# Query projection moved to split float32r products, and the weight-split work on the Vector engine interleaved with the linear-attention query loop

A Trainium2 kernel in raw Bass, reviewed for correctness before it was run.

## The reference

~~~python
import numpy as np
import jax
import jax.numpy as jnp
def _softmax(x, axis=-1):
    return jax.nn.softmax(x, axis=axis)
def _gelu(x):
    return jax.nn.gelu(x, approximate=True)
def _silu(x):
    return jax.nn.silu(x)
def _sigmoid(x):
    return jax.nn.sigmoid(x)
def _layernorm(x, axis=-1, eps=1e-05):
    m = jnp.mean(x, axis=axis, keepdims=True)
    v = jnp.var(x, axis=axis, keepdims=True)
    return (x - m) / jnp.sqrt(v + eps)
def _scatter_add(tgt, idx, src, axis=0):
    return tgt.at[idx].add(src)
def _segment_sum(src, seg, n):
    return jax.ops.segment_sum(src, seg, n)
kernel_name = 'mk_perceiver_d1_seqx_r2_7542b3'
def setup_inputs(seed: int=0):
    np.random.seed(seed)
    _w = jnp.asarray
    def _rec_inputs():
        import jax
        import jax.numpy as jnp
        _rk = jax.random.key(seed)
        x = -0.0002928 + 1 * jax.random.normal(jax.random.fold_in(_rk, 1), (2, 512, 512), jnp.float32)
        _lenS = 512 - jax.random.randint(jax.random.fold_in(_rk, 7), (2,), 0, max(1, 512 // 4) + 1, jnp.int32)
        _lenS2 = 8192 - jax.random.randint(jax.random.fold_in(_rk, 8), (2,), 0, max(1, 8192 // 4) + 1, jnp.int32)
        _ctx_1024P = jax.random.normal(jax.random.fold_in(_rk, 11), (2, 16, 512), jnp.float32)
        _ctx_1024c = jax.random.dirichlet(jax.random.fold_in(_rk, 511), 0.3 * jnp.ones((16,), jnp.float32), (2, 8192))
        _ctx_1024t = jnp.einsum('bsk,bkd->bsd', _ctx_1024c, _ctx_1024P)
        _ctx_1024t = _ctx_1024t * jax.lax.rsqrt(jnp.mean(jnp.square(_ctx_1024t)) + 1e-12) * 0.953939
        ctx_1024 = -1.39393e-06 + 0.999914 * (_ctx_1024t + 0.3 * jax.random.normal(jax.random.fold_in(_rk, 611), (2, 8192, 512), jnp.float32))
        return (x, ctx_1024)
    x, ctx_1024 = _rec_inputs()
    def _L0_xattn_setup():
        import jax, jax.numpy as jnp
        import numpy as np
        D_MODEL = 512
        N_HEAD = 16
        D_HEAD = D_MODEL // N_HEAD
        key = jax.random.key(seed)
        ks = jax.random.split(key, 6)
        B, L, M = (2, 1024, 1024)
        q = jax.random.normal(ks[0], (B, L, D_MODEL), dtype=jnp.float32)
        kv = jax.random.normal(ks[1], (B, L, D_MODEL), dtype=jnp.float32)
        mem = jax.random.normal(ks[2], (B, M, D_MODEL), dtype=jnp.float32)
        s = 1.0 / np.sqrt(D_MODEL)
        w_q = jax.random.normal(ks[3], (D_MODEL, D_MODEL), dtype=jnp.float32) * s
        w_kv = jax.random.normal(ks[4], (D_MODEL, 2 * D_HEAD), dtype=jnp.float32) * s
        w_concat = jax.random.normal(ks[5], (D_MODEL, D_MODEL), dtype=jnp.float32) * s
        return {'q': q, 'kv': kv, 'mem': mem, 'w_q': w_q, 'w_kv': w_kv, 'w_concat': w_concat}
    _L0_xattn_all = _L0_xattn_setup()
    _L0_xattn_in = {k: v for k, v in _L0_xattn_all.items() if k in ('w_q', 'w_kv', 'w_concat')}
    del _L0_xattn_all
    def _L0_attn_setup():
        import jax, jax.numpy as jnp
        import numpy as np
        B, N, C, H = (4, 4096, 512, 16)
        D = C // H
        key = jax.random.key(seed)
        k1, k2, k3 = jax.random.split(key, 3)
        scale_in = 1.0 / np.sqrt(C)
        return {'x': jax.random.normal(k1, (B, N, C), dtype=jnp.float32), 'w_qkv': jax.random.normal(k2, (C, 3 * C), dtype=jnp.float32) * scale_in, 'b_qkv': jnp.zeros((3 * C,), dtype=jnp.float32), 'w_proj': jax.random.normal(k3, (C, C), dtype=jnp.float32) * scale_in, 'b_proj': jnp.zeros((C,), dtype=jnp.float32)}
    _L0_attn_all = _L0_attn_setup()
    _L0_attn_in = {k: v for k, v in _L0_attn_all.items() if k in ('w_qkv', 'b_qkv', 'w_proj', 'b_proj')}
    del _L0_attn_all
    def _L0_ffn_setup():
        import jax, jax.numpy as jnp
        import numpy as np
        B, N, D, E, R, K = (4, 1024, 512, 8, 128, 2)
        key = jax.random.key(seed)
        ks = jax.random.split(key, 5)
        scale = 0.02
        return {'x': jax.random.normal(ks[0], (B, N, D), dtype=jnp.float32), 'gate_w': jax.random.normal(ks[1], (D, E), dtype=jnp.float32) * scale, 'Wu': jax.random.normal(ks[2], (E, D, R), dtype=jnp.float32) * scale, 'Wv': jax.random.normal(ks[3], (E, D, R), dtype=jnp.float32) * scale, 'Wo': jax.random.normal(ks[4], (E, R, D), dtype=jnp.float32) * scale}
    _L0_ffn_all = _L0_ffn_setup()
    _L0_ffn_in = {k: v for k, v in _L0_ffn_all.items() if k in ('gate_w', 'Wu', 'Wv', 'Wo')}
    del _L0_ffn_all
    return {'x': x, 'ctx_1024': ctx_1024, 'L0_xattn_w_q': _L0_xattn_in['w_q'], 'L0_xattn_w_kv': _L0_xattn_in['w_kv'], 'L0_xattn_w_concat': _L0_xattn_in['w_concat'], 'L0_attn_w_qkv': _L0_attn_in['w_qkv'], 'L0_attn_b_qkv': _L0_attn_in['b_qkv'], 'L0_attn_w_proj': _L0_attn_in['w_proj'], 'L0_attn_b_proj': _L0_attn_in['b_proj'], 'L0_ffn_gate_w': _L0_ffn_in['gate_w'], 'L0_ffn_Wu': _L0_ffn_in['Wu'], 'L0_ffn_Wv': _L0_ffn_in['Wv'], 'L0_ffn_Wo': _L0_ffn_in['Wo']}
def reference(x, ctx_1024, L0_xattn_w_q, L0_xattn_w_kv, L0_xattn_w_concat, L0_attn_w_qkv, L0_attn_b_qkv, L0_attn_w_proj, L0_attn_b_proj, L0_ffn_gate_w, L0_ffn_Wu, L0_ffn_Wv, L0_ffn_Wo):
    import jax
    import jax.numpy as jnp
    def _L0_xattn_ref(q, kv, mem, w_q, w_kv, w_concat):
        import jax, jax.numpy as jnp
        import numpy as np
        D_MODEL = 512
        N_HEAD = 16
        D_HEAD = D_MODEL // N_HEAD
        B, L, D = q.shape
        c = jnp.concatenate([mem, kv], axis=1)
        qh = (q @ w_q).reshape(B, L, N_HEAD, D_HEAD).transpose(0, 2, 1, 3)
        kvp = c @ w_kv
        k, v = (kvp[..., :D_HEAD], kvp[..., D_HEAD:])
        attn_score = jnp.einsum('bhid,bjd->bhij', qh, k) / np.sqrt(D_HEAD)
        attn_prob = jax.nn.softmax(attn_score, axis=-1)
        out = jnp.einsum('bhij,bjd->bhid', attn_prob, v)
        out = out.transpose(0, 2, 1, 3).reshape(B, L, D)
        return out @ w_concat
    def _L0_attn_ref(x, w_qkv, b_qkv, w_proj, b_proj):
        import jax, jax.numpy as jnp
        import numpy as np
        B, N, C, H = (4, 4096, 512, 16)
        D = C // H
        Bx, Nx, Cx = x.shape
        qkv = x @ w_qkv + b_qkv
        qkv = qkv.reshape(Bx, Nx, 3, H, D)
        qkv = jnp.transpose(qkv, (2, 0, 3, 1, 4))
        q, k, v = (qkv[0], qkv[1], qkv[2])
        q = jax.nn.elu(q) + 1.0
        k = jax.nn.elu(k) + 1.0
        kv = jnp.einsum('bhnd,bhne->bhde', k, v)
        out = jnp.einsum('bhnd,bhde->bhne', q, kv)
        z = 1.0 / (jnp.einsum('bhnd,bhd->bhn', q, k.sum(axis=2)) + 1e-08)
        out = out * z[..., None]
        out = jnp.transpose(out, (0, 2, 1, 3)).reshape(Bx, Nx, Cx)
        out = out @ w_proj + b_proj
        return out
    def _L0_ffn_ref(x, gate_w, Wu, Wv, Wo):
        import jax, jax.numpy as jnp
        import numpy as np
        B, N, D, E, R, K = (4, 1024, 512, 8, 128, 2)
        logits = jnp.einsum('bnd,de->bne', x, gate_w)
        topv, topi = jax.lax.top_k(logits, K)
        w = jax.nn.softmax(topv, axis=-1)
        u = jnp.einsum('bnd,edr->bner', x, Wu)
        v = jnp.einsum('bnd,edr->bner', x, Wv)
        s = jax.nn.silu(u) * v
        Y = jnp.einsum('bner,erd->bned', s, Wo)
        y_sel = jnp.take_along_axis(Y, topi[..., None], axis=2)
        out = jnp.einsum('bnkd,bnk->bnd', y_sel, w)
        return out
    x = x + _L0_xattn_ref(_layernorm(x, axis=-1), ctx_1024, ctx_1024, L0_xattn_w_q, L0_xattn_w_kv, L0_xattn_w_concat)
    x = x + _L0_attn_ref(_layernorm(x, axis=-1), L0_attn_w_qkv, L0_attn_b_qkv, L0_attn_w_proj, L0_attn_b_proj)
    x = x + _L0_ffn_ref(_layernorm(x, axis=-1), L0_ffn_gate_w, L0_ffn_Wu, L0_ffn_Wv, L0_ffn_Wo)
    return x
_drawn_inputs = setup_inputs
def setup_inputs(seed=0):
    import zlib
    import numpy as np
    out = dict(_drawn_inputs(seed))
    spreads = {'L0_attn_b_qkv': (0.0, 0.1), 'L0_attn_b_proj': (0.0, 0.1)}
    factors = {'L0_ffn_gate_w': 4.381, 'L0_ffn_Wu': 4.048, 'L0_ffn_Wv': 3.909, 'L0_ffn_Wo': 3.856}
    for name, (base, spread) in spreads.items():
        noise = np.random.default_rng([zlib.crc32(name.encode()), seed]).standard_normal(out[name].shape)
        drawn = base * np.exp(spread * noise) if base else spread * noise
        out[name] = jnp.asarray(drawn.astype(out[name].dtype))
    for name, factor in factors.items():
        out[name] = (out[name] * factor).astype(out[name].dtype)
    return out
~~~

## The kernel before

This version passed the check below.

Parts that the change does not touch are left out, as marked.

~~~python
from contextlib import ExitStack
import concourse.bass as bass
from concourse import mybir
ALU = mybir.AluOpType
ACT = mybir.ActivationFunctionType
F32 = mybir.dt.float32
F32R = mybir.dt.float32r
F16 = mybir.dt.float16
BF16 = mybir.dt.bfloat16
I32 = mybir.dt.int32
AX = mybir.AxisListType.X
P = 128
N_BANK = 512
DH = 32
SHIFT_UNIT = 64.0
EPS_LN = 1e-5
EPS_Z = 1e-8
EXPONENT_BITS = 0x7F800000
GAP_LIMIT = 60.0
def perceiver_block(nc, x, ctx_in, w_q, w_kv, w_concat, w_qkv, b_qkv, w_proj, b_proj, gate_w, w_u, w_v, w_o, out):
    B, L, D = x.shape
    M = ctx_in.shape[1]
    H = D // DH
    E, _, R = w_u.shape
    DC = D // P
    LT = L // P
    TT = B * LT
    NG = B * M // N_BANK
    GB = NG // B
    KT = M // P
    UNITS = B * H
    STEPS = KT // 2
    NP = 8
    LEAD = 5
    SCALE = float(DH) ** -0.5
    CONSTS = 2 + 4 + 9 + E
    OC = 2 * DH + 1
    with ExitStack() as stack:
        def sb(name, shape, dt=F32):
            return stack.enter_context(nc.sbuf_tensor(name, shape, dt))
        def sem(name):
            return stack.enter_context(nc.semaphore(name))
        psum = stack.enter_context(nc.psum_tensor("psum", [P, 8, N_BANK], F32))
        resid = sb("resid", [P, TT, D])
        wkv_hi = sb("wkv_hi", [P, DC, 4 * DH], F32R)
        with ExitStack() as same:
            wkv_sb = same.enter_context(nc.sbuf_tensor("wkv_sb", [P, DC, 4, DH], F32))
# ... lines 48 to 74 left out
        with ExitStack() as same:
            arena = same.enter_context(nc.sbuf_tensor("arena", [P, 176 * 256 + 64], F32))
        def parts_of_arena(prefix, blocks, holder):
            made, at = {}, 0
            for kib, size in list(blocks.items()) + [(176.25, 0)]:
                if kib > at:
                    holder.enter_context(nc.sbuf_tensor("%s_gap%d" % (prefix, at), [P, int((kib - at) * 256)], F32))
                if size:
                    made[kib] = holder.enter_context(nc.sbuf_tensor("%s_%d" % (prefix, kib), [P, size * 256], F32R))
                at = kib + size
            return made
        with ExitStack() as same:
            context_parts = parts_of_arena("context_parts", {128: 16, 160.25: 16}, same)
        late_parts = parts_of_arena("late_parts", {0: 8, 8: 8, 16: 8, 24: 8, 32: 8, 40: 8, 48: 8, 56: 16, 72: 8, 80: 8, 88: 8,
                                                   96: 8, 104: 8, 112: 8, 120: 8, 128: 8, 160.25: 16}, stack)
        def region(kib, shape, dt=F32):
            n = 1
            for s in shape:
                n *= s
            size = 4 if dt == F32 else 2
            a = arena[:, int(kib * 256):int(kib * 256) + n * size // 4]
            if size == 2:
                a = a.bitcast(dt)
            names = "abcd"[:len(shape)]
            if len(shape) == 1:
                return a
            return a.rearrange("p (%s) -> p %s" % (" ".join(names), " ".join(names)), **dict(zip(names, shape)))
        featT = region(160.25, [DC, TT * P])
        def chunks(part, n):
            return part[:].rearrange("p (a n) -> p a n", a=n)
        kparts = region(0, [B * M], F16)
        kvT = region(32, [B * M])
        vT = [region(16, [GB // 4, N_BANK]), region(136.25, [GB // 4, N_BANK])]
        ctx_ring = region(96, [4, 4, D])
        ctxT_hi = context_parts[128][:].rearrange("p (s c n) -> p s c n", s=2, c=DC)
        ctxT_lo = context_parts[160.25][:].rearrange("p (s c n) -> p s c n", s=2, c=DC)
        xnorm = region(32, [TT, D])
        wq_sb = region(48, [DC, D])
        qT = region(144.25, [2 * DC, N_BANK])
        qparts = region(32, [UNITS, L], F16)
        prob = region(64, [NP, 2 * N_BANK])
        prob_lo = region(160.25, [NP, 2 * N_BANK], BF16)
        qhi = region(112.25, [2 * DC, N_BANK], F16)
        v_sb = region(96, [B * KT, OC], F16)
        sums = region(112.25, [UNITS, LT, OC])
        sum_rec = region(96, [UNITS, LT])
        heads = region(64, [TT, D])
        qlo = region(120.25, [2 * DC, N_BANK], F16)
# ... lines 123 to 127 left out
        wqkv_sb = [region(8 * i, [DC, D]) for i in range(3)]
        wqkv_lo = [chunks(late_parts[8 * i], DC) for i in range(3)]
        wqkv_hi = [chunks(late_parts[32 + 8 * i], DC) for i in range(3)]
        wproj_sb = region(24, [DC, D])
        wproj_lo = chunks(late_parts[24], DC)
        wproj_hi = chunks(late_parts[72], DC)
        feat_hi = chunks(late_parts[160.25], DC)
        feat_lo = chunks(late_parts[56], DC)
# ... lines 136 to 172 left out
        ffs_hi, ffs_lo = ffs[:, 0], ffs[:, 1]
        names = """x_loaded wq_loaded wkv_loaded ctx_loaded0 ctx_loaded1 ctx_loaded2 ctx_loaded3 consts_ready
            dve_link act_link bn_done std_done xn_ready xT_tp xT_copied q_mm q_copied
            ctx_tp ctxT_copied ctxT_split wkv_split ext_ready key_hi unit_rows kv_mm kv_copied stat_done kparts_ready v_scaled q_ready qparts_loaded0 qparts_loaded1 wc_loaded v_tp v_hi v_copied
            max_scores max_read shift_cols shift_tp shift_ready shift_loaded shift_final q_hi qpos_ready qneg_ready box_mm box_hi_ready box_ready box_read box_loaded gap_ready gap_count flag_ready
            scores_ready exp_done lo_ready prob_slot_free out_slot_free heads_ready sums_done
            late_loaded concat_tp concat_copied concat_mm concat_added ffnw_loaded bias_loaded
            qkv_q qkv_qexp qkv_qdone qkv_k qkv_kb qkv_kexp qkv_kdone qkv_v qkv_vdone state_mm state_done
            la_mm la_done la_tp la_copied proj_mm proj_added
            xT_split wqkv_high wqkv_split wproj_high wproj_split ffnw_high ffnw_split la_split
            gate_high gate_split logit_rows logit_rows_copied logit_tp logit_read logit_done gate_exp gate_done ffn_u ffn_v ffn_sigmoid ffn_s ffn_s_hi ffn_s_split ffn_y ffn_added out_done""".split()
        s = {n: sem(n) for n in names}
        x_loaded, wq_loaded, wkv_loaded, consts_ready = (s[n] for n in ("x_loaded", "wq_loaded", "wkv_loaded", "consts_ready"))
        ctx_loaded = [s[f"ctx_loaded{i}"] for i in range(4)]
        x_dram = x.rearrange("b (t p) d -> p (b t) d", p=P)
        out_dram = out.rearrange("b (t p) d -> p (b t) d", p=P)
        ctx_dram = ctx_in.rearrange("b m d -> (b m) d").rearrange("(g t p) d -> g p t d", p=P, t=4)
        block = stack.enter_context(nc.Block())
        @block.sync
        def _(sp):
            def load(dst, src, signal):
                return sp.dma_start(dst, src).then_inc(signal, 16)
            load(resid[:], x_dram, x_loaded)
            for c in range(4):
                load(ctx_ring[:, c], ctx_dram[c], ctx_loaded[c])
                if c == 0:
                    for i in range(4):
                        lo = 0 if i < 3 else DH
                        load(wkv_sb[:, :, i, :], w_kv.rearrange("(c p) n -> p c n", p=P)[:, :, lo:lo + DH], wkv_loaded)
                    load(wq_sb, w_q.rearrange("(c p) n -> p c n", p=P), wq_loaded)
            with sp.Fori(1, NG // 4) as i:
                for c in range(4):
                    sp.wait_ge(s["ctx_tp"], i * 8 + (2 * c - 6))
                    load(ctx_ring[:, c], ctx_dram[bass.ds(4 * i + c, 1)].rearrange("g p t d -> p (g t) d"), ctx_loaded[c])
            qv = qparts.rearrange("p (c j) l -> p c j l", j=4)
            sp.wait_ge(s["v_tp"], KT // 16)
            sp.wait_ge(s["kparts_ready"], 1)
            for b in range(B):
                sp.wait_ge(s["q_ready"], b + 1)
                cs = slice(b * DC, (b + 1) * DC)
                for j in range(4):
                    rows = slice(DH * j, DH * (j + 1))
                    load(qv[0:DH, cs, j, :], qhi[rows, cs, :], s[f"qparts_loaded{b}"])
                    load(qv[DH:2 * DH, cs, j, :], qhi[rows, cs, :], s[f"qparts_loaded{b}"])
                    load(qv[2 * DH:3 * DH, cs, j, :], qlo[rows, cs, :], s[f"qparts_loaded{b}"])
            for b in range(B):
                sp.wait_ge(s["box_ready"], b + 1)
                for c in range(DC):
                    load(qv[3 * DH:3 * DH + 1, b * DC + c], box_hi[b][0:4, c], s["box_loaded"])
                    load(qv[3 * DH + 1:3 * DH + 2, b * DC + c], box_lo[b][0:4, c], s["box_loaded"])
            sp.wait_ge(s["box_loaded"], 32 * B * DC)
            sp.wait_ge(s["flag_ready"], 1)
# ... lines 225 to 278 left out
            assert done[0] == CONSTS
            pool.wait_ge(s["v_tp"], KT // 16)
            nc.gpsimd.memset(kparts[3 * DH:3 * DH + 2, M:2 * M], SHIFT_UNIT).then_inc(s["unit_rows"], 1)
        @block.scalar
        def _(act):
            def layernorm_std(k):
                act.wait_ge(s["bn_done"], k + 1)
                nc.scalar.activation(std[:], mv[:, :, 1], ACT.Sqrt).then_inc(s["std_done"], 1)
            layernorm_std(0)
            for i in range(2 * DC):
                b, c = divmod(i, DC)
                act.wait_ge(s["xT_tp"], i + 1)
                nc.scalar.copy(featT[:, c, b * L:(b + 1) * L], psum[:, i, :]).then_inc(s["xT_copied"], 1)
            for i in range(2 * DC):
                act.wait_ge(s["q_mm"], i + 1)
                nc.scalar.copy(qT[:, i], psum[:, i, :]).then_inc(s["q_copied"], 1)
            def copy_context(c, group):
                for half in range(2):
                    act.wait_ge(s["ctx_tp"], group * 2 + (half + 1))
                    if half == 0:
                        act.wait_ge(s["kv_mm"], group + 1)
                    nc.scalar.copy(ctxT_hi[:, c % 2, 2 * half:2 * half + 2, :],
                                   psum[:, 2 * half:2 * half + 2, :]).then_inc(s["ctxT_copied"], 1)
            def copy_keys(c, group):
# ... lines 303 to 305 left out
            def some(start, size):
                return slice(start, start + size) if isinstance(start, int) else bass.ds(start, size)
            def scale_keys(b, start, size):
                keys = some(start, size)
# ... lines 310 to 353 left out
            def bound_high(b):
                act.wait_ge(s["box_mm"], (b + 1) * DC)
                if b:
                    act.wait_ge(s["q_ready"], 1)
                nc.scalar.copy(box_hi[b][0:4], psum[0:4, b * DC:(b + 1) * DC, :]).then_inc(s["box_hi_ready"], 1)
            act.wait_ge(s["ext_ready"], 1)
            queries_above(0)
# ... lines 361 to 407 left out
            for part in range(3):
                nc.scalar.copy(wqkv_hi[part], wqkv_sb[part])\
                    .then_inc(s["wqkv_high"], 1)
            nc.scalar.copy(wproj_hi, wproj_sb).then_inc(s["wproj_high"], 1)
            act.wait_ge(s["bias_loaded"], 64)
            nc.scalar.copy(gate_hi[:], gate_sb[:]).then_inc(s["gate_high"], 1)
            layernorm_std(1)
            for i in range(2 * DC):
                b, c = divmod(i, DC)
                act.wait_ge(s["xT_tp"], 2 * DC + i + 1)
                nc.scalar.copy(feat_hi[:, c, b * L:(b + 1) * L], psum[:, i, :]).then_inc(s["xT_copied"], 1)
            act.wait_ge(s["bias_loaded"], 64)
            for i in range(2 * DC):
# ... lines 421 to 435 left out
            for i in range(TT):
# ... lines 437 to 439 left out
                if i < E:
                    half, e = divmod(i, E // 2)
                    for high, loaded in ((wu_hi, wu_sb), (wv_hi, wv_sb), (wo_hi, wo_sb)):
                        nc.scalar.copy(high[half][:, e], loaded[half][:, e]).then_inc(s["ffnw_high"], 1)
            layernorm_std(2)
            for i in range(2 * DC):
                b, c = divmod(i, DC)
                act.wait_ge(s["xT_tp"], 4 * DC + i + 1)
                nc.scalar.copy(feat_hi[:, c, b * L:(b + 1) * L], psum[:, i, :]).then_inc(s["xT_copied"], 1)
            for b in range(B):
                act.wait_ge(s["logit_rows"], b + 1)
                nc.scalar.copy(lg_rows[0:E, b], psum[0:E, 6 + b, :]).then_inc(s["logit_rows_copied"], 1)
            def products_high(i):
                act.wait_ge(s["ffn_s"], i + 1)
                if i >= 2:
                    act.wait_ge(s["ffn_y"], (i - 1) * LT)
                nc.scalar.copy(ffs_hi[:, i % 2], fft[:, i % 2]).then_inc(s["ffn_s_hi"], 1)
            def sigmoid(i):
                act.wait_ge(s["ffn_u"], i + 1)
# ... lines 459 to 471 left out
        def _(dve):
# ... lines 473 to 477 left out
            def statistics(t):
                return nc.vector.bn_stats(bn6[:, t], resid[:, t])
            def layernorm(k, dst):
                link(statistics(TT - 1))
                for t in range(TT):
                    last = nc.vector.bn_aggr(mv[:, t], bn6[:, t])
                link(last)
                nc.vector.tensor_scalar(mv[:, :, 1], mv[:, :, 1], EPS_LN, None, ALU.add).then_inc(s["bn_done"], 1)
                dve.wait_ge(s["std_done"], k + 1)
                link(nc.vector.reciprocal(rstd[:], std[:]))
                for t in range(TT):
                    nc.vector.tensor_scalar(dst[:, t], resid[:, t], mv[:, t, 0:1], rstd[:, t:t + 1],
                                            ALU.subtract, ALU.mult).then_inc(s["xn_ready"], 1)
            dve.wait_ge(x_loaded, 16)
            for t in range(TT - 1):
                statistics(t)
            layernorm(0, xnorm)
            dve.wait_ge(wkv_loaded, 64)
            wkv_flat = wkv_sb[:].rearrange("p c a n -> p c (a n)")
            link(nc.vector.tensor_copy(wkv_hi[:], wkv_flat))
            nc.vector.tensor_tensor(wkv_lo[:], wkv_flat, wkv_hi[:].bitcast(F32), ALU.subtract).then_inc(s["wkv_split"], 1)
            def split_context(c, group):
                for half in range(2):
                    dve.wait_ge(s["ctxT_copied"], group * 2 + (half + 1))
                    fs = slice(2 * half, 2 * half + 2)
                    nc.vector.tensor_tensor(ctxT_lo[:, c % 2, fs, :], psum[:, fs, :], ctxT_hi[:, c % 2, fs, :].bitcast(F32),
                                            ALU.subtract).then_inc(s["ctxT_split"], 1)
            def extremes(group):
                dve.wait_ge(s["kv_copied"], group + 1)
                src = kvT[:, bass.ds(group * N_BANK, N_BANK)]
                nc.vector.tensor_reduce(kstat[:, 0, bass.ds(group, 1)], src, AX, ALU.max)
                nc.vector.tensor_reduce(kstat[:, 1, bass.ds(group, 1)], src, AX, ALU.min).then_inc(s["stat_done"], 1)
            def key_low(b, start, size, count):
                dve.wait_ge(s["key_hi"], count)
                keys = slice(start, start + size) if isinstance(start, int) else bass.ds(start, size)
                return nc.vector.scalar_tensor_tensor(kparts[DH:2 * DH, keys], kvT[DH:2 * DH, keys],
                                                      kinv[DH:2 * DH, b:b + 1], kparts[DH:2 * DH, keys],
                                                      ALU.mult, ALU.subtract)
            def box_of_keys(b):
                dve.wait_ge(s["stat_done"], GB * (b + 1))
# ... lines 518 to 579 left out
            def queries_low(b):
                cs = slice(b * DC, (b + 1) * DC)
                dve.wait_ge(s["q_hi"], b + 1)
                nc.vector.scalar_tensor_tensor(qlo[:, cs], qT[:, cs], qpow[:, b:b + 1], qhi[:, cs],
                                               ALU.mult, ALU.subtract).then_inc(s["q_ready"], 1)
            def value_low(i):
                dve.wait_ge(s["v_hi"], i + 1)
                tiles = slice(16 * i, 16 * (i + 1))
                v_of = v_sb[:, tiles].rearrange("p (j t) c -> p j t c", j=4)
                nc.vector.tensor_tensor(v_of[:, :, :, DH:2 * DH], psum[:, (i + 4) % 8, :].rearrange("p (t j d) -> p j t d", t=4, j=4),
                                        v_of[:, :, :, 0:DH], ALU.subtract).then_inc(s["v_copied"], 1)
            def bound(b):
                dve.wait_ge(s["box_hi_ready"], b + 1)
# ... lines 593 to 616 left out
            with dve.If(dve.value_load(go_general[0:1, 0:1], min_val=0, max_val=1) > 0):
# ... lines 618 to 634 left out
                nc.vector.scalar_tensor_tensor(shift_lo[:], psum[:, 0, 0:P], -1.0 / SHIFT_UNIT, shift_hi[:],
                                               ALU.mult, ALU.subtract).then_inc(s["shift_ready"], 1)
            with dve.Fori(0, UNITS * STEPS // NP) as i:
                for j in range(0, NP, 2):
# ... lines 639 to 644 left out
            nc.vector.reciprocal(sum_rec, sums[:, :, :, 2 * DH]).then_inc(s["sums_done"], 1)
            nc.vector.tensor_tensor(sums[:, :, :, 0:DH], sums[:, :, :, 0:DH], sums[:, :, :, DH:2 * DH], ALU.add)\
                .then_inc(s["sums_done"], 1)
            dve.wait_ge(s["sums_done"], 2)
# ... lines 649 to 653 left out
                        .then_inc(s["heads_ready"], 1)
            for t in range(TT):
                dve.wait_ge(s["concat_mm"], t + 1)
                nc.vector.tensor_tensor(resid[:, t], psum[:, 2 + t % 2, :], resid[:, t], ALU.add)\
                    .then_inc(s["concat_added"], 1)
                dve.wait_ge(s["concat_added"], t + 1)
                if t < TT - 1:
                    statistics(t)
            layernorm(1, xn2)
            def low_part(dst, src, high):
                return nc.vector.tensor_tensor(dst, src, high.bitcast(F32), ALU.subtract)
            def split_tokens(k):
                for i in range(2 * DC):
                    b, c = divmod(i, DC)
                    cols = slice(b * L, (b + 1) * L)
                    dve.wait_ge(s["xT_copied"], 2 * DC * k + i + 1)
                    low_part(feat_lo[:, c, cols], psum[:, i, :], feat_hi[:, c, cols]).then_inc(s["xT_split"], 1)
            def split_wqkv(part):
                dve.wait_ge(s["wqkv_high"], part + 1)
                low_part(wqkv_lo[part], wqkv_sb[part], wqkv_hi[part]).then_inc(s["wqkv_split"], 1)
            split_wqkv(0)
            split_tokens(1)
            split_wqkv(1)
            split_wqkv(2)
            dve.wait_ge(s["gate_high"], 1)
            low_part(gate_lo[:], gate_sb[:], gate_hi[:]).then_inc(s["gate_split"], 1)
            for t in range(TT):
                link(nc.vector.tensor_tensor(resid[:, t], resid[:, t], bproj_sb[:], ALU.add))
            dve.wait_ge(s["wproj_high"], 1)
            low_part(wproj_lo, wproj_sb, wproj_hi).then_inc(s["wproj_split"], 1)
            dve.wait_ge(s["bias_loaded"], 64)
            for i in range(2 * DC):
                b, c = divmod(i, DC)
                dve.wait_ge(s["qkv_qexp"], i + 1)
                link(nc.vector.tensor_scalar(elb[:, 0], psum[:, i % 2, :], bq_sb[:, c:c + 1], 0.0, ALU.add, ALU.max))
                nc.vector.scalar_tensor_tensor(qf[:, c, b * L:(b + 1) * L], ela[:, i % 2], 1.0, elb[:, 0],
                                               ALU.min, ALU.add).then_inc(s["qkv_qdone"], 1)
                dve.wait_ge(s["qkv_qdone"], i + 1)
            link(nc.vector.memset(vf[:, :, :, P:P + 1], 1.0))
            for t in range(TT):
                dve.wait_ge(s["qkv_k"], t + 1)
                nc.vector.tensor_tensor(kf[:, t], psum[:, 2 + t % 2, :], bias_kv[:, 0:D], ALU.add).then_inc(s["qkv_kb"], 1)
                dve.wait_ge(s["qkv_v"], t + 1)
                nc.vector.tensor_tensor(vf[:, t, :, 0:P], psum[:, 4 + t % 2, :].rearrange("p (c n) -> p c n", c=DC),
                                        bias_kv[:, D:2 * D].rearrange("p (c n) -> p c n", c=DC), ALU.add)\
                    .then_inc(s["qkv_vdone"], 1)
                dve.wait_ge(s["qkv_kexp"], t + 1)
                link(nc.vector.tensor_scalar(kf[:, t], kf[:, t], 0.0, None, ALU.max))
                nc.vector.scalar_tensor_tensor(kf[:, t], ela[:, t % 2], 1.0, kf[:, t], ALU.min, ALU.add)\
                    .then_inc(s["qkv_kdone"], 1)
            for i in range(2 * DC):
# ... lines 705 to 726 left out
            def split_expert(k):
                dve.wait_ge(s["ffnw_high"], 3 * (k + 1))
                half, e = divmod(k, E // 2)
                for low, loaded, high in ((wu_lo, wu_sb, wu_hi), (wv_lo, wv_sb, wv_hi), (wo_lo, wo_sb, wo_hi)):
                    last = low_part(low[half][:, e], loaded[half][:, e], high[half][:, e])
                last.then_inc(s["ffnw_split"], 1)
            for t in range(TT):
                cols = slice(t * P, (t + 1) * P)
                dve.wait_ge(s["la_copied"], t + 1)
                low_part(feat_lo[:, :, cols], psum[:, 4 + t % 2, :].rearrange("p (c q) -> p c q", c=DC), feat_hi[:, :, cols])\
                    .then_inc(s["la_split"], 1)
                if t:
                    add_projection(t - 1)
                    dve.wait_ge(s["proj_added"], t)
                    statistics(t - 1)
                if 1 <= t <= 2:
                    split_expert(t - 1)
            add_projection(TT - 1)
            dve.wait_ge(s["proj_added"], TT)
            layernorm(2, xn2)
            split_tokens(2)
            def add_experts(i):
                e, b = divmod(i, B)
                for t in range(LT):
                    k = i * LT + t
                    dve.wait_ge(s["ffn_y"], k + 1)
                    tok = b * LT + t
                    if e:
                        dve.wait_ge(s["ffn_added"], k - B * LT + 1)
                    nc.vector.scalar_tensor_tensor(resid[:, tok], psum[:, 4 + k % 4, :], gate[:, tok, e:e + 1],
                                                   resid[:, tok], ALU.mult, ALU.add).then_inc(s["ffn_added"], 1)
            def expert_products(i):
                dve.wait_ge(s["ffn_sigmoid"], i + 1)
# ... lines 760 to 765 left out
                dve.wait_ge(s["ffn_s_hi"], i + 1)
                low_part(ffs_lo[:, i % 2], fft[:, i % 2], ffs_hi[:, i % 2]).then_inc(s["ffn_s_split"], 1)
            expert_products(0)
            dve.wait_ge(consts_ready, CONSTS)
# ... lines 770 to 784 left out
            nc.vector.tensor_tensor(lg[:], lg[:], gmax[:].rearrange("p (t o) -> p t o", o=1).broadcast_to([P, TT, E]),
                                    ALU.subtract).then_inc(s["logit_done"], 1)
            dve.wait_ge(s["gate_exp"], 1)
            link(nc.vector.tensor_tensor(gate[:], ge[:], rank[:], ALU.mult))
# ... lines 789 to 797 left out
            add_experts(E * B - 1)
        @block.tensor
        def _(pe):
            def transpose_tokens(k, src):
                for i in range(2 * DC):
                    b, c = divmod(i, DC)
                    if c == 0:
                        pe.wait_ge(s["xn_ready"], k * TT + (b + 1) * LT)
                    for t in range(LT):
                        last = nc.tensor.transpose(psum[:, i, t * P:(t + 1) * P],
                                                   src[:, b * LT + t, c * P:(c + 1) * P], ident[:])
                    last.then_inc(s["xT_tp"], 1)
            pe.wait_ge(consts_ready, 2)
            transpose_tokens(0, xnorm)
            pe.wait_ge(wq_loaded, 16)
            pe.wait_ge(s["xT_copied"], 2 * DC)
            for i in range(2 * DC):
                b, m = divmod(i, DC)
                for c in range(DC):
                    last = nc.tensor.matmul(psum[:, i, :], wq_sb[:, c, m * P:(m + 1) * P],
                                            featT[:, c, b * L:(b + 1) * L], start=(c == 0), stop=(c == DC - 1))
                last.then_inc(s["q_mm"], 1)
            pe.wait_ge(s["q_copied"], 2 * DC)
            pe.wait_ge(s["wkv_split"], 1)
            pe.sem_inc(s["kv_mm"], 2)
            def transpose_context(c, loaded, copied):
                pe.wait_ge(ctx_loaded[c], loaded)
                for half in range(2):
                    if copied is not None:
                        pe.wait_ge(s["ctxT_split"], copied + half)
                    for cc in range(2):
                        for t in range(4):
                            f = 2 * half + cc
                            last = nc.tensor.transpose(psum[:, f, t * P:(t + 1) * P],
                                                       ctx_ring[:, c, t, f * P:(f + 1) * P], ident[:])
                    last.then_inc(s["ctx_tp"], 1)
            def multiply_context(c, copied, free):
# ... lines 835 to 837 left out
                products = [(w, t, f) for f in range(DC) for w, t in ((wkv_hi, ctxT_hi), (wkv_hi, ctxT_lo), (wkv_lo, ctxT_hi))]
                for n, (w, t, f) in enumerate(products):
                    last = nc.tensor.matmul(psum[:, 4 + c % 2, :], w[:, f], t[:, c % 2, f, :],
                                            start=(n == 0), stop=(n == len(products) - 1))
# ... lines 842 to 894 left out
            with pe.If(pe.value_load(go_general[0:1, 0:1], min_val=0, max_val=1) > 0):
# ... lines 896 to 907 left out
                pe.wait_ge(s["shift_cols"], 1)
                nc.tensor.transpose(psum[:, 0, 0:P], shiftc[:], ident[:]).then_inc(s["shift_tp"], 1)
            pe.wait_ge(s["shift_final"], 1)
            pe.sem_inc(s["exp_done"], 2)
# ... lines 912 to 955 left out
                    unit(b, pair * 2 + 1, 1, (b, pair * 2 + 2))
                unit(b, H - 2, 0, (b, H - 1))
                unit(b, H - 1, 1, (b + 1, 0) if b + 1 < B else None)
            pe.wait_ge(s["wc_loaded"], 16)
            def token_products(src_rows, dst, weights, cols, signal):
                for c in range(DC):
                    last = nc.tensor.matmul(dst, featT[:, c, src_rows], weights[:, c, cols],
                                            start=(c == 0), stop=(c == DC - 1))
                last.then_inc(signal, 1)
            def split_products(dst, left, right, signal):
                pairs = [(left[0](c), right[0](c)) for c in range(DC)] + [(left[0](c), right[1](c)) for c in range(DC)] + \
                    [(left[1](c), right[0](c)) for c in range(DC)]
                for n, (l, r) in enumerate(pairs):
                    last = nc.tensor.matmul(dst, l, r, start=(n == 0), stop=(n == len(pairs) - 1))
                last.then_inc(signal, 1)
            def parts(high, low, cols):
                return lambda c: high[:, c, cols], lambda c: low[:, c, cols]
            def concat(t):
                pe.wait_ge(s["concat_copied"], t + 1)
                if t >= 2:
                    pe.wait_ge(s["concat_added"], t - 1)
                token_products(slice(t * P, (t + 1) * P), psum[:, 2 + t % 2, :], wc_sb, slice(0, D), s["concat_mm"])
            for t in range(TT):
                pe.wait_ge(s["heads_ready"], t + 1)
                if t >= 2:
                    pe.wait_ge(s["concat_copied"], t - 1)
                for c in range(DC):
                    last = nc.tensor.transpose(psum[:, t % 2, c * P:(c + 1) * P], heads[:, t, c * P:(c + 1) * P], ident[:])
                last.then_inc(s["concat_tp"], 1)
                if t:
                    concat(t - 1)
            concat(TT - 1)
            transpose_tokens(1, xn2)
            pe.wait_ge(s["wqkv_split"], 1)
            for i in range(2 * DC):
                b, m = divmod(i, DC)
                if m == 0:
                    pe.wait_ge(s["xT_split"], (b + 1) * DC)
                if i >= 2:
                    pe.wait_ge(s["qkv_qdone"], i - 1)
                split_products(psum[:, i % 2, :], parts(wqkv_hi[0], wqkv_lo[0], slice(m * P, (m + 1) * P)),
                               parts(feat_hi, feat_lo, slice(b * L, (b + 1) * L)), s["qkv_q"])
            pe.wait_ge(s["wqkv_split"], 3)
            for t in range(TT):
                rows = slice(t * P, (t + 1) * P)
                if t >= 2:
                    pe.wait_ge(s["qkv_kb"], t - 1)
                split_products(psum[:, 2 + t % 2, :], parts(feat_hi, feat_lo, rows), parts(wqkv_hi[1], wqkv_lo[1], slice(0, D)),
                               s["qkv_k"])
                if t >= 2:
                    pe.wait_ge(s["qkv_vdone"], t - 1)
                split_products(psum[:, 4 + t % 2, :], parts(feat_hi, feat_lo, rows), parts(wqkv_hi[2], wqkv_lo[2], slice(0, D)),
                               s["qkv_v"])
            pe.wait_ge(s["qkv_qdone"], 2 * DC)
            for i in range(2 * DC):
                b, c = divmod(i, DC)
                pe.wait_ge(s["qkv_kdone"], (b + 1) * LT)
                pe.wait_ge(s["qkv_vdone"], (b + 1) * LT)
# ... lines 1014 to 1020 left out
            for t in range(TT):
# ... lines 1022 to 1027 left out
                last.then_inc(s["la_mm"], 1)
            pe.wait_ge(s["wproj_split"], 1)
            def project(t):
                pe.wait_ge(s["la_split"], t + 1)
                if t >= 2:
                    pe.wait_ge(s["proj_added"], t - 1)
                split_products(psum[:, 6 + t % 2, :], parts(feat_hi, feat_lo, slice(t * P, (t + 1) * P)),
                               parts(wproj_hi, wproj_lo, slice(0, D)), s["proj_mm"])
            for t in range(TT):
                pe.wait_ge(s["la_done"], t + 1)
                if t >= 2:
                    pe.wait_ge(s["la_split"], t - 1)
                for c in range(DC):
                    last = nc.tensor.transpose(psum[:, 4 + t % 2, c * P:(c + 1) * P], la[:, t, c * P:(c + 1) * P], ident[:])
                last.then_inc(s["la_tp"], 1)
                if t:
                    project(t - 1)
            project(TT - 1)
            transpose_tokens(2, xn2)
            pe.wait_ge(s["xT_split"], 4 * DC)
            pe.wait_ge(s["gate_split"], 1)
            for b in range(B):
                split_products(psum[0:E, 6 + b, :], parts(gate_hi, gate_lo, slice(0, E)),
                               parts(feat_hi, feat_lo, slice(b * L, (b + 1) * L)), s["logit_rows"])
            def transpose_logits():
                pe.wait_ge(s["logit_rows_copied"], B)
                for t in range(TT):
                    last = nc.tensor.transpose(psum[:, 7, t * E:(t + 1) * E], lg_rows[0:E, t // LT, (t % LT) * P:(t % LT + 1) * P],
                                               ident[0:E, 0:E])
                last.then_inc(s["logit_tp"], 1)
            def expert_out(i):
                e, b = divmod(i, B)
                if i == 0:
                    pe.wait_ge(s["logit_read"], 1)
                pe.wait_ge(s["ffn_s_split"], i + 1)
                half, k_half = divmod(e, E // 2)
                high, low = wo_hi[half][:, k_half, :], wo_lo[half][:, k_half, :]
                for t in range(LT):
                    k = i * LT + t
# ... lines 1067 to 1071 left out
                    nc.tensor.matmul(dst, ffs_hi[:, i % 2, rows], low, start=False, stop=False)
                    nc.tensor.matmul(dst, ffs_lo[:, i % 2, rows], high, start=False, stop=True).then_inc(s["ffn_y"], 1)
            for i in range(E * B):
                e, b = divmod(i, B)
                if i >= 2:
                    pe.wait_ge(s["ffn_s"], i - 1)
                half, k_half = divmod(e, E // 2)
                pe.wait_ge(s["ffnw_split"], e + 1)
                for bank, high, low, signal in ((0, wu_hi, wu_lo, s["ffn_u"]), (2, wv_hi, wv_lo, s["ffn_v"])):
                    split_products(psum[:, bank + i % 2, :], parts(high[half][:, k_half], low[half][:, k_half], slice(0, R)),
# ... lines 1082 to 1087 left out
_INS = ['x', 'ctx_1024', 'L0_xattn_w_q', 'L0_xattn_w_kv', 'L0_xattn_w_concat', 'L0_attn_w_qkv', 'L0_attn_b_qkv',
        'L0_attn_w_proj', 'L0_attn_b_proj', 'L0_ffn_gate_w', 'L0_ffn_Wu', 'L0_ffn_Wv', 'L0_ffn_Wo']
_OUTS = [((2, 512, 512), 'float32')]
def kernel(**inputs):
# ... lines 1092 to 1097 left out
    for name in _INS:
        a = _np.ascontiguousarray(inputs[name])
        arrays[f"in_{name}_dram"] = a
        args.append(nc.dram_tensor(f"in_{name}_dram", a.shape, _mybir.dt.from_np(a.dtype), kind="ExternalInput").ap())
    for i, (shape, dtype) in enumerate(_OUTS):
        dt = _mybir.dt.from_np(_np.dtype(dtype))
        args.append(nc.dram_tensor(f"out_{i}_dram", shape, dt, kind="ExternalOutput").ap())
# ... lines 1105 to 1109 left out
~~~

## The change

The query projection of the cross-attention ran as a plain float32 matmul. It now uses the three-product float32r split (high·high, high·low, low·high) that the key/value and later projections already use, with the parts placed in arena space that is idle before the context arrives. The `w_q` load moves ahead of the context loads so the split can start early. In the linear-attention stage, the remaining weight splits and the bias addition to `resid` move into the gaps of the query loop, so the Tensor engine waits less for the Vector engine.

~~~diff
--- before.py
+++ after.py
@@ -83,9 +83,9 @@
                     made[kib] = holder.enter_context(nc.sbuf_tensor("%s_%d" % (prefix, kib), [P, size * 256], F32R))
                 at = kib + size
             return made
         with ExitStack() as same:
-            context_parts = parts_of_arena("context_parts", {128: 16, 160.25: 16}, same)
+            context_parts = parts_of_arena("context_parts", {48: 8, 56: 8, 64: 16, 128: 16, 160.25: 16}, same)
         late_parts = parts_of_arena("late_parts", {0: 8, 8: 8, 16: 8, 24: 8, 32: 8, 40: 8, 48: 8, 56: 16, 72: 8, 80: 8, 88: 8,
                                                    96: 8, 104: 8, 112: 8, 120: 8, 128: 8, 160.25: 16}, stack)
         def region(kib, shape, dt=F32):
             n = 1
@@ -109,8 +109,10 @@
         ctxT_hi = context_parts[128][:].rearrange("p (s c n) -> p s c n", s=2, c=DC)
         ctxT_lo = context_parts[160.25][:].rearrange("p (s c n) -> p s c n", s=2, c=DC)
         xnorm = region(32, [TT, D])
         wq_sb = region(48, [DC, D])
+        wq_lo, wq_hi = chunks(context_parts[48], DC), chunks(context_parts[56], DC)
+        x_lo, x_hi = chunks(context_parts[64], DC), chunks(context_parts[160.25], DC)
         qT = region(144.25, [2 * DC, N_BANK])
         qparts = region(32, [UNITS, L], F16)
         prob = region(64, [NP, 2 * N_BANK])
         prob_lo = region(160.25, [NP, 2 * N_BANK], BF16)
@@ -178,9 +180,9 @@
             scores_ready exp_done lo_ready prob_slot_free out_slot_free heads_ready sums_done
             late_loaded concat_tp concat_copied concat_mm concat_added ffnw_loaded bias_loaded
             qkv_q qkv_qexp qkv_qdone qkv_k qkv_kb qkv_kexp qkv_kdone qkv_v qkv_vdone state_mm state_done
             la_mm la_done la_tp la_copied proj_mm proj_added
-            xT_split wqkv_high wqkv_split wproj_high wproj_split ffnw_high ffnw_split la_split
+            xT_split wq_high wq_split wqkv_high wqkv_split wproj_high wproj_split ffnw_high ffnw_split la_split
             gate_high gate_split logit_rows logit_rows_copied logit_tp logit_read logit_done gate_exp gate_done ffn_u ffn_v ffn_sigmoid ffn_s ffn_s_hi ffn_s_split ffn_y ffn_added out_done""".split()
         s = {n: sem(n) for n in names}
         x_loaded, wq_loaded, wkv_loaded, consts_ready = (s[n] for n in ("x_loaded", "wq_loaded", "wkv_loaded", "consts_ready"))
         ctx_loaded = [s[f"ctx_loaded{i}"] for i in range(4)]
@@ -192,15 +194,15 @@
         def _(sp):
             def load(dst, src, signal):
                 return sp.dma_start(dst, src).then_inc(signal, 16)
             load(resid[:], x_dram, x_loaded)
+            load(wq_sb, w_q.rearrange("(c p) n -> p c n", p=P), wq_loaded)
             for c in range(4):
                 load(ctx_ring[:, c], ctx_dram[c], ctx_loaded[c])
                 if c == 0:
                     for i in range(4):
                         lo = 0 if i < 3 else DH
                         load(wkv_sb[:, :, i, :], w_kv.rearrange("(c p) n -> p c n", p=P)[:, :, lo:lo + DH], wkv_loaded)
-                    load(wq_sb, w_q.rearrange("(c p) n -> p c n", p=P), wq_loaded)
             with sp.Fori(1, NG // 4) as i:
                 for c in range(4):
                     sp.wait_ge(s["ctx_tp"], i * 8 + (2 * c - 6))
                     load(ctx_ring[:, c], ctx_dram[bass.ds(4 * i + c, 1)].rearrange("g p t d -> p (g t) d"), ctx_loaded[c])
@@ -284,12 +286,14 @@
             def layernorm_std(k):
                 act.wait_ge(s["bn_done"], k + 1)
                 nc.scalar.activation(std[:], mv[:, :, 1], ACT.Sqrt).then_inc(s["std_done"], 1)
             layernorm_std(0)
+            act.wait_ge(wq_loaded, 16)
+            nc.scalar.copy(wq_hi, wq_sb).then_inc(s["wq_high"], 1)
             for i in range(2 * DC):
                 b, c = divmod(i, DC)
                 act.wait_ge(s["xT_tp"], i + 1)
-                nc.scalar.copy(featT[:, c, b * L:(b + 1) * L], psum[:, i, :]).then_inc(s["xT_copied"], 1)
+                nc.scalar.copy(x_hi[:, c, b * L:(b + 1) * L], psum[:, i, :]).then_inc(s["xT_copied"], 1)
             for i in range(2 * DC):
                 act.wait_ge(s["q_mm"], i + 1)
                 nc.scalar.copy(qT[:, i], psum[:, i, :]).then_inc(s["q_copied"], 1)
             def copy_context(c, group):
@@ -491,8 +495,19 @@
             dve.wait_ge(x_loaded, 16)
             for t in range(TT - 1):
                 statistics(t)
             layernorm(0, xnorm)
+            def low_part(dst, src, high):
+                return nc.vector.tensor_tensor(dst, src, high.bitcast(F32), ALU.subtract)
+            def split_tokens(k, low, high):
+                for i in range(2 * DC):
+                    b, c = divmod(i, DC)
+                    cols = slice(b * L, (b + 1) * L)
+                    dve.wait_ge(s["xT_copied"], 2 * DC * k + i + 1)
+                    low_part(low[:, c, cols], psum[:, i, :], high[:, c, cols]).then_inc(s["xT_split"], 1)
+            dve.wait_ge(s["wq_high"], 1)
+            low_part(wq_lo, wq_sb, wq_hi).then_inc(s["wq_split"], 1)
+            split_tokens(0, x_lo, x_hi)
             dve.wait_ge(wkv_loaded, 64)
             wkv_flat = wkv_sb[:].rearrange("p c a n -> p c (a n)")
             link(nc.vector.tensor_copy(wkv_hi[:], wkv_flat))
             nc.vector.tensor_tensor(wkv_lo[:], wkv_flat, wkv_hi[:].bitcast(F32), ALU.subtract).then_inc(s["wkv_split"], 1)
@@ -659,37 +674,32 @@
                 dve.wait_ge(s["concat_added"], t + 1)
                 if t < TT - 1:
                     statistics(t)
             layernorm(1, xn2)
-            def low_part(dst, src, high):
-                return nc.vector.tensor_tensor(dst, src, high.bitcast(F32), ALU.subtract)
-            def split_tokens(k):
-                for i in range(2 * DC):
-                    b, c = divmod(i, DC)
-                    cols = slice(b * L, (b + 1) * L)
-                    dve.wait_ge(s["xT_copied"], 2 * DC * k + i + 1)
-                    low_part(feat_lo[:, c, cols], psum[:, i, :], feat_hi[:, c, cols]).then_inc(s["xT_split"], 1)
             def split_wqkv(part):
                 dve.wait_ge(s["wqkv_high"], part + 1)
                 low_part(wqkv_lo[part], wqkv_sb[part], wqkv_hi[part]).then_inc(s["wqkv_split"], 1)
             split_wqkv(0)
-            split_tokens(1)
-            split_wqkv(1)
-            split_wqkv(2)
-            dve.wait_ge(s["gate_high"], 1)
-            low_part(gate_lo[:], gate_sb[:], gate_hi[:]).then_inc(s["gate_split"], 1)
-            for t in range(TT):
-                link(nc.vector.tensor_tensor(resid[:, t], resid[:, t], bproj_sb[:], ALU.add))
-            dve.wait_ge(s["wproj_high"], 1)
-            low_part(wproj_lo, wproj_sb, wproj_hi).then_inc(s["wproj_split"], 1)
+            split_tokens(1, feat_lo, feat_hi)
+            def between(i):
+                if i in (1, 3):
+                    split_wqkv((i + 1) // 2)
+                if i == 4:
+                    dve.wait_ge(s["gate_high"], 1)
+                    low_part(gate_lo[:], gate_sb[:], gate_hi[:]).then_inc(s["gate_split"], 1)
+                if i == 5:
+                    dve.wait_ge(s["wproj_high"], 1)
+                    low_part(wproj_lo, wproj_sb, wproj_hi).then_inc(s["wproj_split"], 1)
+                link(nc.vector.tensor_tensor(resid[:, i], resid[:, i], bproj_sb[:], ALU.add))
             dve.wait_ge(s["bias_loaded"], 64)
             for i in range(2 * DC):
                 b, c = divmod(i, DC)
                 dve.wait_ge(s["qkv_qexp"], i + 1)
                 link(nc.vector.tensor_scalar(elb[:, 0], psum[:, i % 2, :], bq_sb[:, c:c + 1], 0.0, ALU.add, ALU.max))
                 nc.vector.scalar_tensor_tensor(qf[:, c, b * L:(b + 1) * L], ela[:, i % 2], 1.0, elb[:, 0],
                                                ALU.min, ALU.add).then_inc(s["qkv_qdone"], 1)
                 dve.wait_ge(s["qkv_qdone"], i + 1)
+                between(i)
             link(nc.vector.memset(vf[:, :, :, P:P + 1], 1.0))
             for t in range(TT):
                 dve.wait_ge(s["qkv_k"], t + 1)
                 nc.vector.tensor_tensor(kf[:, t], psum[:, 2 + t % 2, :], bias_kv[:, 0:D], ALU.add).then_inc(s["qkv_kb"], 1)
@@ -743,9 +753,9 @@
                     split_expert(t - 1)
             add_projection(TT - 1)
             dve.wait_ge(s["proj_added"], TT)
             layernorm(2, xn2)
-            split_tokens(2)
+            split_tokens(2, feat_lo, feat_hi)
             def add_experts(i):
                 e, b = divmod(i, B)
                 for t in range(LT):
                     k = i * LT + t
@@ -806,18 +816,24 @@
                     for t in range(LT):
                         last = nc.tensor.transpose(psum[:, i, t * P:(t + 1) * P],
                                                    src[:, b * LT + t, c * P:(c + 1) * P], ident[:])
                     last.then_inc(s["xT_tp"], 1)
+            def split_products(dst, left, right, signal):
+                pairs = [(left[0](c), right[0](c)) for c in range(DC)] + [(left[0](c), right[1](c)) for c in range(DC)] + \
+                    [(left[1](c), right[0](c)) for c in range(DC)]
+                for n, (l, r) in enumerate(pairs):
+                    last = nc.tensor.matmul(dst, l, r, start=(n == 0), stop=(n == len(pairs) - 1))
+                last.then_inc(signal, 1)
+            def parts(high, low, cols):
+                return lambda c: high[:, c, cols], lambda c: low[:, c, cols]
             pe.wait_ge(consts_ready, 2)
             transpose_tokens(0, xnorm)
-            pe.wait_ge(wq_loaded, 16)
-            pe.wait_ge(s["xT_copied"], 2 * DC)
+            pe.wait_ge(s["wq_split"], 1)
+            pe.wait_ge(s["xT_split"], 2 * DC)
             for i in range(2 * DC):
                 b, m = divmod(i, DC)
-                for c in range(DC):
-                    last = nc.tensor.matmul(psum[:, i, :], wq_sb[:, c, m * P:(m + 1) * P],
-                                            featT[:, c, b * L:(b + 1) * L], start=(c == 0), stop=(c == DC - 1))
-                last.then_inc(s["q_mm"], 1)
+                split_products(psum[:, i, :], parts(wq_hi, wq_lo, slice(m * P, (m + 1) * P)),
+                               parts(x_hi, x_lo, slice(b * L, (b + 1) * L)), s["q_mm"])
             pe.wait_ge(s["q_copied"], 2 * DC)
             pe.wait_ge(s["wkv_split"], 1)
             pe.sem_inc(s["kv_mm"], 2)
             def transpose_context(c, loaded, copied):
@@ -961,16 +977,8 @@
                 for c in range(DC):
                     last = nc.tensor.matmul(dst, featT[:, c, src_rows], weights[:, c, cols],
                                             start=(c == 0), stop=(c == DC - 1))
                 last.then_inc(signal, 1)
-            def split_products(dst, left, right, signal):
-                pairs = [(left[0](c), right[0](c)) for c in range(DC)] + [(left[0](c), right[1](c)) for c in range(DC)] + \
-                    [(left[1](c), right[0](c)) for c in range(DC)]
-                for n, (l, r) in enumerate(pairs):
-                    last = nc.tensor.matmul(dst, l, r, start=(n == 0), stop=(n == len(pairs) - 1))
-                last.then_inc(signal, 1)
-            def parts(high, low, cols):
-                return lambda c: high[:, c, cols], lambda c: low[:, c, cols]
             def concat(t):
                 pe.wait_ge(s["concat_copied"], t + 1)
                 if t >= 2:
                     pe.wait_ge(s["concat_added"], t - 1)
@@ -989,9 +997,9 @@
             pe.wait_ge(s["wqkv_split"], 1)
             for i in range(2 * DC):
                 b, m = divmod(i, DC)
                 if m == 0:
-                    pe.wait_ge(s["xT_split"], (b + 1) * DC)
+                    pe.wait_ge(s["xT_split"], (b + 3) * DC)
                 if i >= 2:
                     pe.wait_ge(s["qkv_qdone"], i - 1)
                 split_products(psum[:, i % 2, :], parts(wqkv_hi[0], wqkv_lo[0], slice(m * P, (m + 1) * P)),
                                parts(feat_hi, feat_lo, slice(b * L, (b + 1) * L)), s["qkv_q"])
@@ -1043,9 +1051,9 @@
                 if t:
                     project(t - 1)
             project(TT - 1)
             transpose_tokens(2, xn2)
-            pe.wait_ge(s["xT_split"], 4 * DC)
+            pe.wait_ge(s["xT_split"], 6 * DC)
             pe.wait_ge(s["gate_split"], 1)
             for b in range(B):
                 split_products(psum[0:E, 6 + b, :], parts(gate_hi, gate_lo, slice(0, E)),
                                parts(feat_hi, feat_lo, slice(b * L, (b + 1) * L)), s["logit_rows"])
~~~

## The check

The check is the build for the chip, then a run in the instruction-level simulator with its race detector on. The run must end, and the outputs must be finite and agree with the reference within bounds. The ways it can end:

A. it passes
B. a data race: two accesses to the same memory (SBUF, PSUM or DRAM) that nothing orders, a PSUM bank conflict among them
C. a semaphore race: a wait that different increments can meet, or an increment or clear that is not ordered with a wait and can change what the wait sees
D. deadlock or hang: instructions wait on each other for ever, whether the build finds the cycle, the simulator stops, or the run times out
E. NaN or inf turns up in an output or on the way
F. wrong values: finite, but they differ from the reference by more than the check allows
G. a read of memory that was never written or still holds another tile's data, or an access out of bounds
H. the build refuses the kernel: no space, an operand or instruction that the hardware rules do not allow, or a check of the builder such as low-precision accumulation
I. the chip stops the program with an error

## The review, before the run

**Arena placement.** The new parts cover 48–56 (`wq_lo`), 56–64 (`wq_hi`), 64–80 (`x_lo`) and 160.25–176.25 KiB (`x_hi`). `parts_of_arena` creates gaps 0–48, 80–128 and 144–160.25, so each part sits at its key.
- `xnorm` (32–48), `ctx_ring` (96–128), `ctxT_hi` (128–144) and `qT` (144.25–160.25) do not touch them.
- `wq_lo` shares the bytes of `wq_sb`. The subtraction is in place at identical addresses, as `wqkv_lo` over `wqkv_sb` already was.
- `kvT` (32–96) and `ctxT_lo` (160.25) reuse the bytes later. ScalarE key copies and VectorE context splits follow context transposes or products, which TensorE issues after its query products.

**`w_q`.** The DMA signals `wq_loaded`, ScalarE waits for 16 and copies to `wq_hi`. VectorE waits `wq_high` 1 before overwriting `wq_sb`, and TensorE waits `wq_split` 1. TensorE no longer needs its own wait on the DMA, because that order is transitive.

**PSUM in stage 0.** Transposes fill banks 0–7. ScalarE copies bank i, and VectorE reads bank i only after `xT_copied` reaches i+1, when ScalarE has moved to another bank. TensorE waits `xT_split` 8 before its first query product, so both readers have finished. Each of the eight query groups owns one bank, with `start` on the first of 12 matmuls and `stop` on the last.

**`xT_split` counts.** It now receives 8 in stage 0, 8 in stage 1 and 8 in stage 2.
- The waits are 8, then `(b + 3) * DC` = 12 and 16, then `6 * DC` = 24. Each is the old threshold plus 8, except the first, which is new.
- `xT_copied` thresholds remain `2 * DC * k + i + 1`, and ScalarE already incremented it in stage 0.
- All increments come from VectorE in program order.

**Deadlock in stage 0.** VectorE produces `xn_ready` before it waits on `wq_high` and `xT_copied`. ScalarE needs only `bn_done`, the DMA and `xT_tp`, then `q_mm` for the query copies. TensorE transposes before it waits for the splits. `wkv_split` comes later on VectorE but depends on nothing TensorE does after its wait for it.

**`between(i)`.** The loop has 2·DC = 8 trips and TT = 8, so every `resid` tile gets the bias once.
- Parts 1 and 2 are split at i = 1 and 3. TensorE needs only part 0 during the query loop and waits `wqkv_split` 3 before keys and values.
- Query trip i waits for `qkv_qdone` i−1, which VectorE signals before `between(i)`, so no cycle forms.
- ScalarE issues all `wqkv_high`, `wproj_high` and `gate_high` copies before it handles the stage 1 tokens.
- `bproj_sb` was formerly covered through `gate_high`. The explicit `dve.wait_ge(s["bias_loaded"], 64)` now precedes the loop and covers it.
- None of these operations touches PSUM. The split results must survive until the later projections have read them, so nothing else may claim those bytes before then.
- The bias addition still goes through `link`, and `layernorm(1, xn2)` has finished reading `resid`.

**Scope, dtypes, initialisation.** `low_part`, `split_tokens`, `split_products` and `parts` are defined before first use in their engine function. Matmul operands are written through F32R views. The four `c` values times two batches fill `x_hi` and `x_lo` completely. `featT` remains for the concat stage. Two more semaphores bring the list to about 113, below the 256 that the Trainium skill's overview gives per core, of which some are reserved.

**Numerics.** The dropped low·low term is of second order in the rounding. The same split already serves keys and values, the linear-attention projections and the router logits. A flipped top-2 choice would need a very close tie.

**Least trust.** The omitted lines deserve the least: an unshown wait on `xT_split` with an old threshold would now pass 8 too early, and an early use of 56–80 KiB would collide. Nothing visible suggests either. Data that outlives stage 0 could not sit at 56–80, because `kvT` overwrites it.

Chances: A 0.89, B 0.04, C 0.01, D 0.01, E 0.005, F 0.02, G 0.01, H 0.01, I 0.005.

Forecast: A

## The result

The version passed the check.

## Why

The version passed, so what needs explaining is why the riskiest places hold.

**Shared `xT_split` counter.** Stage 0 now adds eight increments before the two stages that already used it.
- TensorE's waits became `s["xT_split"], 2 * DC` = 8 before the query products, `(b + 3) * DC` = 12 and 16 in stage 1, and `6 * DC` = 24 in stage 2. All increments come from VectorE in program order, so 12 means the first four stage 1 splits are done.
- Had `(b + 1) * DC` stayed, its values 4 and 8 would already be met by stage 0. The products could then read `feat_lo` before it was written, and write banks 0 and 1 while they were still being copied and split. Had `4 * DC` = 16 stayed, the router products could have read `feat_lo` as the linear-attention output split left it. Neither slip was run.

**Query operands.** ScalarE copies `wq_hi` from `wq_sb` and signals `wq_high`. VectorE waits on that before writing `wq_lo` over the same bytes, then signals `wq_split`, which TensorE awaits. Without `dve.wait_ge(s["wq_high"], 1)` the subtraction could overwrite `wq_sb` during the copy.

**Arena sharing.** The keys 48, 56, 64, 128 and 160.25 with their sizes give ascending, non-overlapping blocks, and the holder ends at 176.25 KiB, the arena's size. A block that reaches past the next key, or keys out of order, would move a part off its key. `x_hi` shares a block with `ctxT_lo`, and the weight parts and `x_lo` lie where `kvT` is written later. TensorE waits `s["q_copied"], 2 * DC` before the first context transpose, so all query products have finished when later writers are released.

**PSUM in stage 0.** VectorE reads bank i only after `xT_copied` reaches i + 1, so ScalarE has finished with that bank. TensorE reuses the eight banks only after eight splits. Each query result then has its own bank and one group of 12 matmuls. ScalarE copies it after `q_mm` reaches i + 1.

**`between(i)`.** Eight trips cover eight `resid` tiles.
- `split_wqkv(1)` runs at i = 1 and `split_wqkv(2)` at i = 3. TensorE waits for `wqkv_split` 3 only after issuing all its query products, and those need part 0 alone. A wait for 3 before that loop would deadlock, because VectorE's trip 3 needs a query result first.
- The bias addition was previously ordered behind the bias load through `gate_high`. The addition at i = 0 now precedes that wait, but `dve.wait_ge(s["bias_loaded"], 64)` stands before the loop.

**Numerics.** Of the four products of the parts, the code leaves out low times low. The pass shows that the result is within the bounds.

The evidence does not settle the size of the numeric margin, whether the change is faster, or what the omitted lines contribute beyond the fact that the whole passes. No run with a part left out is shown.

## On a chip

The pass does not show how the chip rounds the float32r copies and products that the split relies on, nor any timing; nothing shown measures either. The Trainium skill's page "PSUM — Partial Sum Buffer" says that two engines accessing the same bank and quadrant at the same time raise an error on hardware, and the visible code of the changed stages keeps them apart with the waits above, but a chip run is not shown.

## The review in hindsight

The forecast was right. The deciding step was rebasing the shared counter: "Each is the old threshold plus 8", checked against eight increments per stage, together with the order of the later writers in the arena. The semaphore count of about 113 is exact when the printed names are counted.

One statement is true but looser than it could be: "Query trip i waits for `qkv_qdone` i−1, which VectorE signals before `between(i)`". A count of i − 1 is already reached in VectorE's trip i − 2, before `between(i - 2)`. The conclusion that no cycle forms stands, and the tighter index states how far TensorE may run ahead.

## What to carry to other kernels

When a helper on a shared semaphore gains an earlier use, list every wait on that semaphore in code order and recompute each threshold from the new total; a stale one can be met too soon. When work moves into a loop, check which waits used to cover its inputs indirectly, and whether a consumer waits for it before feeding that same loop. When new tensors occupy idle arena space, name the wait that holds back the next writer of those bytes.
